# A change to a kernel

A Trainium2 kernel in raw Bass for eight cores. Each change is traced through the code before it is run; then its result is given, and at the end why.

## The inputs

From the reference program:

~~~python
kernel_name = 'mk_seq_preln_d1_jaxref_1024_203db6'
def setup_inputs(seed: int = 0):
    np.random.seed(seed)
    _w = jnp.asarray
    def _L0_attn_setup():
        import jax, jax.numpy as jnp
        import numpy as np
        from math import sqrt
        DIM = 1024
        RANK = 64
        B, T = (4, 4096)
        def _xavier(key, shape):
            fan_in, fan_out = (shape[1], shape[0])
            limit = sqrt(6.0 / (fan_in + fan_out))
            return jax.random.uniform(key, shape, jnp.float32, -limit, limit)
        key = jax.random.key(seed)
        kx, kq, kk, kv = jax.random.split(key, 4)
        return {'x': jax.random.normal(kx, (B, T, DIM), jnp.float32), 'Q': _xavier(kq, (RANK, DIM)), 'K': _xavier(kk, (RANK, DIM)), 'VO': _xavier(kv, (DIM, DIM))}
    _L0_attn_in = _L0_attn_setup()
    def _L0_ffn_setup():
        import jax, jax.numpy as jnp
        import numpy as np
        EPS = 1e-08
        key = jax.random.key(seed)
        kx, kw = jax.random.split(key)
        x = jax.random.normal(kx, (8, 4096, 1024), dtype=jnp.float32)
        weight = jax.random.normal(kw, (1024, 1024), dtype=jnp.float32) * (1.0 / np.sqrt(1024))
        return {'x': x, 'weight': weight}
    _L0_ffn_in = _L0_ffn_setup()
    _d = {
        "L0_attn_x": _L0_attn_in["x"],
        "L0_attn_Q": _L0_attn_in["Q"],
        "L0_attn_K": _L0_attn_in["K"],
        "L0_attn_VO": _L0_attn_in["VO"],
        "L0_ffn_weight": _L0_ffn_in["weight"],
    }
    _x0 = _d["L0_attn_x"]
    _d["L0_attn_x"] = jax.random.normal(jax.random.fold_in(jax.random.key(seed), 1), (4, 4096, 1024), dtype=_x0.dtype)
    del _x0
    return _d
~~~

## The kernel

This version passes the check below. Parts that the changes do not touch are left out, as marked.

~~~python
import numpy as np
import concourse.bass as bass
import concourse.mybir as mybir
from concourse.bass_utils import run_bass_kernel_spmd
from contextlib import ExitStack
F32 = mybir.dt.float32
BF16 = mybir.dt.bfloat16
AX = mybir.AxisListType.X
AF = mybir.ActivationFunctionType
OP = mybir.AluOpType
D = 1024
R = 64
DC = 8
NT = 32
NQ = 16
NG = 8
NB = 4
MAGIC = 12582912.0
S1_EARLY = [(t, j) for j in range(NG) for t in range(4)]
S1_LEAD = [(t, j) for t in range(4, 8) for j in range(NG)]
S1_LATE = [(t, j) for t in range(8, NQ) for j in range(NG)]
S1_ALL = S1_EARLY + S1_LEAD + S1_LATE
S1_BANK = [(2, 3, 6, 7)[s % 4] for s in range(len(S1_EARLY))]
S1_BANK += [4 + s % 4 for s in range(len(S1_LEAD))] + [5 + s % 3 for s in range(len(S1_LATE))]
S1_END = {}
for s, (t, j) in enumerate(S1_ALL):
    S1_END[t // 4] = s + 1
S1_LAG = 6
def s1_bank_free(s):
    return max([u + 1 for u in range(s) if S1_BANK[u] == S1_BANK[s]], default=0)
S1_STEPS = [[] for _ in range(NT + 1)]
for s, (t, j) in enumerate(S1_EARLY):
    S1_STEPS[min(4 * j + 5 + t, NT)].append(s)
def kq_evicted(g):
    return 0 if g < 0 else g + 1 + min(g + 1, NB)
def share(n_items, first, last, slot):
    if not first <= slot <= last:
        return range(0)
    k, n = slot - first, last - first + 1
    return range(n_items * k // n, n_items * (k + 1) // n)
def st_share(n, slot):
    return share(NT, 16, 31, slot) if n == 0 else share(NT, 2, 31, slot)
VO_SLOT = {(t // 4 + 1) * 32 + 8 * (t % 4) + 1: t for t in range(NQ - 4)}
RS_SLOT = {k + 3: t for k, t in VO_SLOT.items()}
AT_SLOT = {k + 7: t for k, t in VO_SLOT.items()}
FF_SLOT = {k + 11: t for k, t in VO_SLOT.items()}
LAST = 32 * NB
WABS_SLOT = {8 + j // 2: (j - 1, j) for j in range(1, DC, 2)}
WTOT_SLOT = 12
WQ_SLOT = {16 + 2 * j: j for j in range(DC)}
TL = NQ - 4
TAIL = [("T", 11), ("V", 12), ("F", 11), ("V", 13), ("V", 14), ("V", 15), ("T", 12), ("F", 12), ("T", 13), ("F", 13),
        ("T", 14), ("F", 14), ("T", 15), ("F", 15)]
PAIRS = [(k, "V", t, 4) for k, t in VO_SLOT.items()] + [(k, "F", t, 4) for k, t in FF_SLOT.items() if k < LAST]
PAIRS = [x[1:] for x in sorted(PAIRS)]
PAIRS += [("V", 12, 2), ("F", 11, 4), ("V", 13, 0), ("V", 14, 4), ("V", 15, 0), ("F", 12, 2), ("F", 13, 4),
          ("F", 14, 2), ("F", 15, 0)]
PAIR_OF = {(kind, t): b for kind, t, b in PAIRS}
def pair_before(kind, t):
    at = [x[:2] for x in PAIRS].index((kind, t))
    same = [x[:2] for x in PAIRS[:at] if x[2] == PAIRS[at][2]]
    return same[-1] if same else None
def build_nc():
    nc = bass.Bass("TRN2", target_bir_lowering=False, dynamic_dma_scratch_size=4096)
    xb = nc.dram_tensor("xb", [128 * NT, D], F32, kind="ExternalInput").ap()
    kq = nc.dram_tensor("kq", [128, DC * 128], F32, kind="ExternalInput").ap()
    vo = nc.dram_tensor("vo", [D, D], F32, kind="ExternalInput").ap()
    wt = nc.dram_tensor("wt", [D, D], F32, kind="ExternalInput").ap()
    y = nc.dram_tensor("y", [128 * NQ, D], F32, kind="ExternalOutput").ap()
    es = ExitStack()
    with es:
        def sb(name, shape, dt=F32):
            return es.enter_context(nc.sbuf_tensor(name, shape, dt))
        def sem(name):
            return es.enter_context(nc.semaphore(name))
        xn = sb("xn", [128, NT * 1024], BF16)
        PT = [sb("PT0", [128, NT * 512], BF16), sb("PT1", [128, NT * 512], BF16)]
        VOc = sb("VOc", [128, DC * 1024], BF16)
        wq = sb("wq", [128, DC * 1024], BF16)
        xkT = sb("xkT", [66, NT * 128], BF16)
        xqT = sb("xqT", [66, NQ * 128], BF16)
        OT = [sb(f"OT{p}", [128, DC * 512], BF16) for p in range(2)]
        hx = [sb(f"hx{p}", [128, D]) for p in range(2)]
        hn = sb("hn", [128, D])
        aq = [sb(f"aq{p}", [128, D], BF16) for p in range(2)]
        aqT = sb("aqT", [128, D], BF16)
        KQT = sb("KQT", [128, DC * 128], BF16)
        ident = sb("ident", [128, 128], BF16)
        ones32 = sb("ones32", [128, 32], BF16)
        onesf = sb("onesf", [128, 128])
# ... lines 91 to 96 left out
        nmr = sb("nmr", [128, NT])
        pmax = sb("pmax", [128, NQ * NG])
        nm = sb("nm", [128, NQ])
        HL = sb("HL", [128, 2 * NQ], BF16)
        ssum = sb("ssum", [128, 512])
        rinv = sb("rinv", [128, NQ])
        asum8 = sb("asum8", [128, 8])
# ... lines 104 to 106 left out
        PT1f = PT[1][:].bitcast(F32)
        xs = [PT1f[:, 1024 * p:1024 * (p + 1)] for p in range(8)]
        xnT = [PT[0][:, 8192 + 4096 * p:8192 + 4096 * (p + 1)] for p in range(2)]
        PT0f = PT[0][:].bitcast(F32)
        hxt = [PT0f[:, 1024 * r:1024 * (r + 1)] for r in range(4)]
        hnt = [PT0f[:, 1024 * r:1024 * (r + 1)] for r in range(4, 8)]
        aTt = [OT[0][:, 1024 * r:1024 * (r + 1)] for r in range(4)]
        def hx_of(t):
            return hx[t % 2][:] if t < TL else hxt[t - TL]
        def aT_of(t):
            return aqT[:] if t < TL else aTt[t - TL]
        pb = [es.enter_context(nc.psum_tensor(f"pb{k}", [128, 512], F32)) for k in range(8)]
# ... lines 119 to 122 left out
        d_r = [sem(f"d_r{p}") for p in range(2)]
        d_o = [sem(f"d_o{p}") for p in range(2)]
        d_t = [sem(f"d_t{r}") for r in range(4)]
        a_hn, v_sc, g_round, a_aq = sem("a_hn"), sem("v_sc"), sem("g_round"), sem("a_aq")
        g_init, g_scaled, g_clip, g_xn = sem("g_init"), sem("g_scaled"), sem("g_clip"), sem("g_xn")
        v_seq = sem("v_seq")
        v_mv, v_nmr, v_s1 = sem("v_mv"), sem("v_nmr"), sem("v_s1")
        a_ln, a_rstd, a_xn, a_xT, a_kq = sem("a_ln"), sem("a_rstd"), sem("a_xn"), sem("a_xT"), sem("a_kq")
        t_xT, t_kq, t_s1 = sem("t_xT"), sem("t_kq"), sem("t_s1")
        v_HL, t_rows, v_rows = sem("v_HL"), sem("t_rows"), sem("v_rows")
        t_st, a_exp, t_pv, a_ot = sem("t_st"), sem("a_exp"), sem("t_pv"), sem("a_ot")
        t_sum, v_ss, t_sr, v_rinv = sem("t_sum"), sem("v_ss"), sem("t_sr"), sem("v_rinv")
        a_wabs, v_wsum, t_wtot, v_ws, a_wq = (sem("a_wabs"), sem("v_wsum"), sem("t_wtot"), sem("v_ws"),
                                              sem("a_wq"))
# ... lines 137 to 148 left out
            def load(t):
                if t >= 2:
                    e.wait_ge(d_o[t % 2], 16 * (t // 2))
                e.dma_start(out=hx[t % 2][:], in_=xb[128 * t:128 * (t + 1), :]).then_inc(d_r[t % 2], 16)
# ... lines 153 to 167 left out
        def _(e):
# ... lines 169 to 181 left out
            for i in range(1, NT, 2):
                e.wait_ge(d_x[i % 8], 16 * (i // 8 + 1))
                e.wait_ge(a_rstd, i // 2 + 1)
                e.tensor_scalar(out=xn[:, 1024 * i:1024 * (i + 1)], in0=xs[i % 8], scalar1=mv[:, 2 * i:2 * i + 1],
                                scalar2=rstd[:, i:i + 1], op0=OP.subtract, op1=OP.mult).then_inc(g_xn, 1)
            e.dma_start(out=VOc[:].rearrange("p (c f) -> p c f", f=1024),
                        in_=vo.rearrange("(c p) f -> p c f", p=128)).then_inc(d_vo, 16)
            e.wait_ge(v_ws, 1)
            for j in range(DC):
                e.tensor_scalar(out=xs[j], in0=xs[j], scalar1=wst[:, 2:3], scalar2=MAGIC,
                                op0=OP.mult, op1=OP.add).then_inc(g_scaled, 1)
                e.wait_ge(g_scaled, j + 1)
                e.tensor_scalar(out=xs[j], in0=xs[j], scalar1=MAGIC + 1.0, scalar2=MAGIC - 1.0,
# ... lines 195 to 201 left out
        def _(e):
            done = [0]
            def own(inst):
                done[0] += 1
                inst.then_inc(v_seq, 1)
            def settle():
                e.wait_ge(v_seq, done[0])
            def half_stats(i, eh):
                p = 12 * (i % 2) + 6 * eh
                own(e.bn_stats(out=st6[:, p:p + 6], in_=xs[i % 8][:, 512 * eh:512 * eh + 512]))
                return done[0]
            def aggregate(i, after):
                p = 12 * (i % 2)
                e.wait_ge(v_seq, after)
                e.bn_aggr(out=mv[:, 2 * i:2 * i + 2], in_=st6[:, p:p + 12]).then_inc(v_mv, 1)
            def shift(k):
                c = slice(2 * k, 2 * k + 2)
                e.wait_ge(a_rstd, k + 1)
                e.scalar_tensor_tensor(out=nmr[:, c], in0=mv[:, 4 * k:4 * k + 4].rearrange("p (t two) -> p t two", two=2)[:, :, 0],
                                       scalar=-1.0, in1=rstd[:, c], op0=OP.mult, op1=OP.mult).then_inc(v_nmr, 1)
            def s1_max(s):
                t, j = S1_ALL[s]
                e.wait_ge(t_s1, s + 1)
                e.reduce_max(out=pmax[:, NG * t + j:NG * t + j + 1], in_=pb[S1_BANK[s]][:], axis=AX).then_inc(v_s1, 1)
            def negmax(n):
                e.wait_ge(v_s1, S1_END[n])
                own(e.tensor_reduce(out=nm[:, 4 * n:4 * n + 4],
                                    in_=pmax[:, 4 * NG * n:4 * NG * (n + 1)].rearrange("p (t j) -> p t j", j=NG),
                                    axis=AX, op=OP.max, negate=True))
                hl = HL[:, 8 * n:8 * n + 8].rearrange("p (t two) -> p t two", two=2)
                settle()
                own(e.tensor_copy(out=hl[:, :, 0], in_=nm[:, 4 * n:4 * n + 4]))
                settle()
                e.tensor_tensor(out=hl[:, :, 1], in0=nm[:, 4 * n:4 * n + 4], in1=hl[:, :, 0],
                                op=OP.subtract).then_inc(v_HL, 1)
            def rows(n):
                e.wait_ge(t_rows, n + 1)
                e.tensor_copy(out=xqT[64:66, 512 * n:512 * n + 512], in_=pb[7][64:66, :]).then_inc(v_rows, 1)
            both = 0
            for i in range(NT):
                e.wait_ge(d_x[i % 8], 16 * (i // 8 + 1))
# ... lines 243 to 250 left out
                if i >= S1_LAG:
                    for s in S1_STEPS[i - S1_LAG]:
                        s1_max(s)
            aggregate(NT - 1, both)
            shift(NT // 2 - 1)
            for now in S1_STEPS[NT - S1_LAG:]:
                for s in now:
                    s1_max(s)
            negmax(0)
            rows(0)
            def weight_scale():
                e.wait_ge(a_wabs, DC)
                e.reduce_sum(out=wst[:, 0:1], in_=asum8[:], axis=AX).then_inc(v_wsum, 1)
                e.wait_ge(t_wtot, 1)
                own(e.tensor_scalar(out=wst[:, 1:2], in0=pb[4][:, 0:1], scalar1=1.0 / (D * D), scalar2=1e-8,
                                    op0=OP.mult, op1=OP.add))
                settle()
                own(e.reciprocal(out=wst[:, 2:3], in_=wst[:, 1:2]))
                e.tensor_scalar_mul(out=wst[:, 3:4], in0=wst[:, 1:2], scalar1=1.0 / 127.0).then_inc(v_ws, 1)
                settle()
            def row_sums(n):
                e.wait_ge(t_sum, n + 1)
                e.tensor_copy(out=ssum[:], in_=pb[7][:]).then_inc(v_ss, 1)
            def row_inv(n):
                e.wait_ge(t_sr, n + 1)
                e.reciprocal(out=rinv[:, 4 * n:4 * n + 4], in_=pb[7][:, 0:4]).then_inc(v_rinv, 1)
            def chain(t):
                p = t % 2
# ... lines 279 to 346 left out
            def out_rows(t):
                h = hx_of(t)
                b = PAIR_OF["F", t]
                e.wait_ge(t_f, t + 1)
                for eh in range(2):
                    c = slice(512 * eh, 512 * eh + 512)
                    e.scalar_tensor_tensor(out=h[:, c], in0=pb[b + eh][:], scalar=tst[:, 8 * t + 7:8 * t + 8],
                                           in1=h[:, c], op0=OP.mult, op1=OP.add).then_inc(v_out, 1)
            for kb in range(NT):
                s1_max(S1_END[0] + kb)
            negmax(1)
            rows(1)
            for n in range(NB):
                for slot in range(8 if n == 0 else 0, 32):
                    k = 32 * n + slot
                    if n == 0:
                        for s in share(2 * NT, 10, 28, slot):
                            s1_max(S1_END[1] + s)
                        if slot == 29:
                            negmax(2)
                            negmax(3)
                        if slot == 31:
                            row_sums(0)
                    if k == WTOT_SLOT:
                        weight_scale()
                    if n >= 1 and slot == 0:
                        row_inv(n - 1)
                    if 1 <= n < 3 and slot == 1:
                        rows(n + 1)
                    if n >= 1 and slot == 4:
                        row_sums(n)
                    if k in VO_SLOT:
# ... lines 379 to 398 left out
        def _(e):
            def rstd_of(k):
                c = slice(2 * k, 2 * k + 2)
                e.wait_ge(v_mv, 2 * k + 2)
                e.activation(out=lnv[:, c], in_=mv[:, 4 * k:4 * k + 4].rearrange("p (t two) -> p t two", two=2)[:, :, 1],
                             func=AF.Ln, bias=eps[:, 0:1]).then_inc(a_ln, 1)
                e.wait_ge(a_ln, k + 1)
                e.activation(out=rstd[:, c], in_=lnv[:, c], func=AF.Exp, scale=-0.5).then_inc(a_rstd, 1)
            def normalise(i):
                e.wait_ge(v_nmr, i // 2 + 1)
                e.activation(out=xn[:, 1024 * i:1024 * (i + 1)], in_=xs[i % 8], func=AF.Identity,
                             bias=nmr[:, i:i + 1], scale=rstd[:, i:i + 1]).then_inc(a_xn, 1)
            def evict_xT(i):
                g, r = divmod(i, 4)
                e.wait_ge(t_xT, i + 1)
                if g >= 2:
                    e.wait_ge(t_kq, g - 1)
                e.copy(out=xnT[g % 2].rearrange("p (c f) -> p c f", f=512)[:, :, 128 * r:128 * r + 128],
                       in_=pbh[4 + i % 2].rearrange("p (c f) -> p c f", f=128)).then_inc(a_xT, 1)
            def evict_kq(g):
                e.wait_ge(t_kq, g + 1)
                e.copy(out=xkT[0:64, 512 * g:512 * g + 512], in_=pb[g % 2][0:64, :]).then_inc(a_kq, 1)
                if g < NB:
                    e.mul(out=xqT[0:64, 512 * g:512 * g + 512], in_=pb[g % 2][64:128, :],
                          mul=1.0 / 32.0).then_inc(a_kq, 1)
            e.wait_ge(g_init, 8)
            rstd_of(0)
            for i in range(NT):
                if i % 2 == 0 and i + 2 < NT:
# ... lines 428 to 431 left out
                    evict_xT(i - 1)
                if i >= 5 and i % 4 == 1:
                    evict_kq(i // 4 - 1)
            evict_xT(NT - 1)
            evict_kq(NG - 1)
            def exps(n, kb):
                e.wait_ge(t_st, NT * n + kb + 1)
                if n == 1 and kb % 4 == 0:
                    e.wait_ge(a_wq, kb // 4 + 1)
                if n >= 2 and kb == 0:
                    e.wait_ge(t_pv, DC * (n - 1))
                    e.wait_ge(t_sum, n - 1)
                e.activation(out=PT[n % 2][:, 512 * kb:512 * kb + 512], in_=pb[2 + kb % 2][:],
                             func=AF.Exp).then_inc(a_exp, 1)
            def evict_ot(n, c):
                e.wait_ge(t_pv, DC * n + c + 1)
                if n >= 2 and c == 0:
                    e.wait_ge(t_vo, 4 * (n - 1))
                e.copy(out=OT[n % 2][:, 512 * c:512 * c + 512], in_=pb[c % 2][:]).then_inc(a_ot, 1)
            def weight_abs(j):
                e.wait_ge(d_w[j], 16)
                if j:
                    e.wait_ge(a_wabs, j)
                e.activation(out=hn[:], in_=xs[j], func=AF.Abs, accum_out=asum8[:, j:j + 1]).then_inc(a_wabs, 1)
            def weight_quant(j):
                e.wait_ge(g_clip, j + 1)
                e.activation(out=wq[:, 1024 * j:1024 * (j + 1)], in_=xs[j], func=AF.Copy, bias=-MAGIC).then_inc(a_wq, 1)
            def rstd2(t):
                s = tst[:, 8 * t:8 * t + 8]
                e.wait_ge(v_mv2, t + 1)
                e.activation(out=s[:, 3:4], in_=s[:, 1:2], func=AF.Ln, bias=eps[:, 0:1]).then_inc(a_ln2, 1)
                e.wait_ge(a_ln2, t + 1)
                e.activation(out=s[:, 3:4], in_=s[:, 3:4], func=AF.Exp, scale=-0.5).then_inc(a_rstd2, 1)
            def evict_aT(t):
                e.wait_ge(t_aT, t + 1)
                if t < TL:
                    if t:
                        e.wait_ge(t_f, t)
                else:
                    e.wait_ge(t_vo, TL)
                e.copy(out=aT_of(t), in_=pbh[6]).then_inc(a_aT, 1)
            def rounded(t):
                e.wait_ge(g_round, t - TL + 1)
                e.wait_ge(t_aT, t - 1)
                e.activation(out=aq[t % 2][:], in_=hnt[t - TL], func=AF.Copy, bias=-MAGIC).then_inc(a_aq, 1)
            def centre(t):
                e.wait_ge(v_mv2, t + 1)
                e.activation(out=hnt[t - TL], in_=hxt[t - TL], func=AF.Identity, bias=tst[:, 8 * t:8 * t + 1],
                             scale=-1.0).then_inc(a_hn, 1)
            for kb in range(NT):
                exps(0, kb)
            evict_ot(0, 0)
            evict_ot(0, 1)
            for n in range(NB):
                for slot in range(8 if n == 0 else 0, 32):
                    k = 32 * n + slot
                    if slot % 4 == 3:
                        evict_ot(n, slot // 4)
                    if k in WQ_SLOT:
                        weight_quant(WQ_SLOT[k])
# ... lines 492 to 519 left out
        def _(e):
            def xpose(i):
                e.wait_ge((a_xn, g_xn)[i % 2], i // 2 + 1)
                if i >= 2:
                    e.wait_ge(a_xT, i - 1)
                for j in range(DC):
                    last = e.transpose(pbh[4 + i % 2][:, 128 * j:128 * j + 128],
                                       xn[:, 1024 * i + 128 * j:1024 * i + 128 * j + 128], ident[:])
                last.then_inc(t_xT, 1)
            def project(g):
                e.wait_ge(a_xT, 4 * g + 4)
                if g >= 2:
                    e.wait_ge(a_kq, kq_evicted(g - 2))
                for c in range(DC):
                    last = e.matmul(pb[g % 2][:], KQT[:, 128 * c:128 * c + 128], xnT[g % 2][:, 512 * c:512 * c + 512],
                                    start=(c == 0), stop=(c == DC - 1))
                last.then_inc(t_kq, 1)
            def s1(s):
                t, j = S1_ALL[s]
                e.wait_ge(a_kq, kq_evicted(max(t // 4, j)))
                if s1_bank_free(s):
                    e.wait_ge(v_s1, s1_bank_free(s))
                e.matmul(pb[S1_BANK[s]][:], xqT[0:66, 128 * t:128 * t + 128], xkT[0:66, 512 * j:512 * j + 512],
                         start=True, stop=True).then_inc(t_s1, 1)
            def rows(n):
                e.wait_ge(v_HL, n + 1)
                if n >= 2:
                    e.wait_ge(v_rinv, n - 1)
                for r in range(4):
                    t = 4 * n + r
                    last = e.matmul(pb[7][64:66, 128 * r:128 * r + 128], HL[:, 2 * t:2 * t + 2], ident[:],
                                    start=True, stop=True)
                last.then_inc(t_rows, 1)
            def st(n, kb):
                e.wait_ge(v_rows, n + 1)
                if NT * n + kb >= 2:
                    e.wait_ge(a_exp, NT * n + kb - 1)
                else:
                    e.wait_ge(v_s1, max(u + 1 for u in range(len(S1_EARLY)) if S1_BANK[u] == 2 + kb))
                e.matmul(pb[2 + kb % 2][:], xkT[0:66, 128 * kb:128 * kb + 128], xqT[0:66, 512 * n:512 * n + 512],
                         start=True, stop=True).then_inc(t_st, 1)
            def pv(n, c, kb):
                if kb == 0 and DC * n + c >= 2:
                    e.wait_ge(a_ot, DC * n + c - 1)
                if c < 1:
                    e.wait_ge(a_exp, NT * n + kb + 1)
                last = e.matmul(pb[c % 2][:], xn[:, 1024 * kb + 128 * c:1024 * kb + 128 * c + 128],
                                PT[n % 2][:, 512 * kb:512 * kb + 512], start=(kb == 0), stop=(kb == NT - 1))
                if kb == NT - 1:
                    last.then_inc(t_pv, 1)
            def sums(n):
                if n == 0:
                    e.wait_ge(v_s1, len(S1_ALL))
                elif n < 3:
                    e.wait_ge(v_rows, n + 2)
                else:
                    e.wait_ge(v_rinv, n)
                for r in range(8):
                    for q in range(4):
                        last = e.matmul(pb[7][32 * q:32 * q + 32, :], ones32[:],
                                        PT[n % 2][:, 512 * (4 * r + q):512 * (4 * r + q) + 512],
                                        start=(r == 0), stop=(r == 7))
                last.then_inc(t_sum, 1)
            def sum_rows(n):
                e.wait_ge(v_ss, n + 1)
                for r in range(4):
                    last = e.matmul(pb[7][:, r:r + 1], ssum[:, 128 * r:128 * r + 128], sel[:], start=True, stop=True)
                last.then_inc(t_sr, 1)
            def pair_free(kind, t):
                prev = pair_before(kind, t)
                if prev is None:
                    e.wait_ge(v_ws, 1)
                elif prev[0] == "V":
                    e.wait_ge(v_hop, 2 * prev[1] + 2)
                else:
                    e.wait_ge(v_out, 2 * prev[1] + 2)
            def proj_out(t):
# ... lines 597 to 599 left out
                if t == 0:
                    e.wait_ge(d_vo, 16)
                for c in range(DC):
                    e.wait_ge(a_ot, DC * n + c + 1)
                    for eh in range(2):
                        last = e.matmul(pb[b + eh][:], OT[n % 2][:, 512 * c + 128 * r:512 * c + 128 * r + 128],
                                        VOc[:, 1024 * c + 512 * eh:1024 * c + 512 * eh + 512],
                                        start=(c == 0), stop=(c == DC - 1))
                last.then_inc(t_vo, 1)
            def apose(t):
                if t < TL:
                    e.wait_ge(v_aq, t + 1)
                else:
                    e.wait_ge(a_aq, t - TL + 1)
                if t:
                    e.wait_ge(a_aT, t)
                for j in range(DC):
                    last = e.transpose(pbh[6][:, 128 * j:128 * j + 128], aq[t % 2][:, 128 * j:128 * j + 128], ident[:])
                last.then_inc(t_aT, 1)
            def ffn(t):
                b = PAIR_OF["F", t]
                e.wait_ge(a_aT, t + 1)
                if t == 0:
                    e.wait_ge(a_wq, DC)
                pair_free("F", t)
                for j in range(DC):
                    for oh in range(2):
                        last = e.matmul(pb[b + oh][:], aT_of(t)[:, 128 * j:128 * j + 128],
                                        wq[:, 1024 * j + 512 * oh:1024 * j + 512 * oh + 512],
                                        start=(j == 0), stop=(j == DC - 1))
                last.then_inc(t_f, 1)
# ... lines 631 to 635 left out
                    project(i // 4 - 1)
                for s in S1_STEPS[i]:
                    s1(s)
            project(NG - 1)
            for s in S1_STEPS[NT]:
                s1(s)
            rows(0)
            st(0, 0)
            st(0, 1)
            for kb in range(NT):
                pv(0, 0, kb)
                pv(0, 1, kb)
                if kb + 2 < NT:
                    st(0, kb + 2)
                s1(S1_END[0] + kb)
            for n in range(NB):
                for slot in range(8 if n == 0 else 0, 32):
                    k = 32 * n + slot
                    now = share(2 * NT, 10, 28, slot) if n == 0 else range(0)
                    for kb in range(8):
                        pv(n, slot // 4, 8 * (slot % 4) + kb)
                        if kb % 2 == 1 and kb // 2 < len(now):
                            s1(S1_END[1] + now[kb // 2])
                    if n == 0:
                        if slot == 9:
                            rows(1)
                            e.wait_ge(v_rows, 2)
                        if slot == 31:
                            sums(0)
                    if k == WTOT_SLOT:
                        e.wait_ge(v_wsum, 1)
                        e.matmul(pb[4][:, 0:1], onesf[:], wst[:, 0:1], start=True, stop=True).then_inc(t_wtot, 1)
                    if n >= 1 and slot == 0:
                        sum_rows(n - 1)
                    if 1 <= n < 3 and slot == 1:
                        rows(n + 1)
                    if n >= 1 and slot == 4:
                        sums(n)
                    if n + 1 < NB:
# ... lines 675 to 691 left out
_NC_CACHE = {}
def get_nc():
    if "nc" not in _NC_CACHE:
        _NC_CACHE["nc"] = build_nc()
    return _NC_CACHE["nc"]
# ... lines 697 to 719 left out
~~~

## The check

Each version is built for the chip and then run in the instruction-level simulator with its race detector on. The run must end, and the outputs must be finite and agree with the reference within bounds. A version can fail by a data race, a semaphore race, a deadlock, NaN or inf, wrong values, a read of memory that it has not written, or a refusal by the build. The simulator fills memory that was never written with NaN and refuses most reads of bytes that still belong to an earlier tile.

## Change 1, to the kernel above

~~~diff
--- before.py
+++ after.py
@@ -17,29 +17,44 @@
 NB = 4
 MAGIC = 12582912.0
 S1_EARLY = [(t, j) for j in range(NG) for t in range(4)]
-S1_LEAD = [(t, j) for t in range(4, 8) for j in range(NG)]
-S1_LATE = [(t, j) for t in range(8, NQ) for j in range(NG)]
-S1_ALL = S1_EARLY + S1_LEAD + S1_LATE
-S1_BANK = [(2, 3, 6, 7)[s % 4] for s in range(len(S1_EARLY))]
-S1_BANK += [4 + s % 4 for s in range(len(S1_LEAD))] + [5 + s % 3 for s in range(len(S1_LATE))]
+S1_LATE = [(t, j) for t in range(4, NQ) for j in range(NG)]
+S1_ALL = S1_EARLY + S1_LATE
+S1_LEAD = 20
+S1_BANK = [(2, 3, 6, 7)[s % 4] for s in range(12)] + [6 + s % 2 for s in range(20)]
+S1_BANK += [(4, 6, 7)[s % 3] for s in range(S1_LEAD)] + [5 + s % 3 for s in range(64 - S1_LEAD)] + [7] * 32
 S1_END = {}
 for s, (t, j) in enumerate(S1_ALL):
     S1_END[t // 4] = s + 1
-S1_LAG = 6
+S1_LAG = 5
+SPLIT = 12
+ROWS_STEP = 17
+ST_STEP = {18 + kb // 3: range(3 * (kb // 3), 3 * (kb // 3) + 3) for kb in range(SPLIT)}
+PV_STEP = {20 + r: range(3 * r, 3 * r + 3) for r in range(4)}
+PV_STEP.update({24 + r: range(12 + 8 * r, 20 + 8 * r) for r in range(8)})
+PV_REST = 76
 def s1_bank_free(s):
     return max([u + 1 for u in range(s) if S1_BANK[u] == S1_BANK[s]], default=0)
 S1_STEPS = [[] for _ in range(NT + 1)]
 for s, (t, j) in enumerate(S1_EARLY):
-    S1_STEPS[min(4 * j + 5 + t, NT)].append(s)
+    S1_STEPS[min(4 * j + 5 + (t // 2 if j < 3 else t), NT)].append(s)
 def kq_evicted(g):
-    return 0 if g < 0 else g + 1 + min(g + 1, NB)
+    return 0 if g < 0 else g + 2 + min(g + 1, NB)
 def share(n_items, first, last, slot):
     if not first <= slot <= last:
         return range(0)
     k, n = slot - first, last - first + 1
     return range(n_items * k // n, n_items * (k + 1) // n)
+def s1_share(n, slot):
+    if n == 0 and slot < 12:
+        return [len(S1_EARLY) + S1_LEAD + 3 * (slot - 8) + k for k in range(3)]
+    if n == 0:
+        return [len(S1_EARLY) + 32 + k for k in share(32, 12, 29, slot)]
+    late = [5, 6, 7, 8, 13, 14, 15, 16, 21, 22, 23, 24, 29, 30, 31]
+    if n == 1 and slot in late:
+        return [len(S1_EARLY) + 64 + k for k in share(32, 0, len(late) - 1, late.index(slot))]
+    return []
 def st_share(n, slot):
-    return share(NT, 16, 31, slot) if n == 0 else share(NT, 2, 31, slot)
+    return share(NT, 17, 31, slot) if n == 0 else share(NT, 2, 31, slot)
 VO_SLOT = {(t // 4 + 1) * 32 + 8 * (t % 4) + 1: t for t in range(NQ - 4)}
 RS_SLOT = {k + 3: t for k, t in VO_SLOT.items()}
 AT_SLOT = {k + 7: t for k, t in VO_SLOT.items()}
@@ -47,7 +62,7 @@
 LAST = 32 * NB
 WABS_SLOT = {8 + j // 2: (j - 1, j) for j in range(1, DC, 2)}
 WTOT_SLOT = 12
-WQ_SLOT = {16 + 2 * j: j for j in range(DC)}
+WQ_SLOT = {17 + 2 * j: j for j in range(DC)}
 TL = NQ - 4
 TAIL = [("T", 11), ("V", 12), ("F", 11), ("V", 13), ("V", 14), ("V", 15), ("T", 12), ("F", 12), ("T", 13), ("F", 13),
         ("T", 14), ("F", 14), ("T", 15), ("F", 15)]
@@ -97,6 +112,9 @@
         nmr = sb("nmr", [128, NT])
         pmax = sb("pmax", [128, NQ * NG])
         nm = sb("nm", [128, NQ])
+        nm1 = sb("nm1", [128, 4])
+        fdif = sb("fdif", [128, 4])
+        fexp = sb("fexp", [128, 4])
         HL = sb("HL", [128, 2 * NQ], BF16)
         ssum = sb("ssum", [128, 512])
         rinv = sb("rinv", [128, NQ])
@@ -107,10 +125,13 @@
         PT1f = PT[1][:].bitcast(F32)
         xs = [PT1f[:, 1024 * p:1024 * (p + 1)] for p in range(8)]
         xnT = [PT[0][:, 8192 + 4096 * p:8192 + 4096 * (p + 1)] for p in range(2)]
+        O1 = [wq[:].bitcast(F32)[:, 512 * c:512 * (c + 1)] for c in range(DC)]
+        factor = hn[:, 0:512]
         PT0f = PT[0][:].bitcast(F32)
         hxt = [PT0f[:, 1024 * r:1024 * (r + 1)] for r in range(4)]
         hnt = [PT0f[:, 1024 * r:1024 * (r + 1)] for r in range(4, 8)]
         aTt = [OT[0][:, 1024 * r:1024 * (r + 1)] for r in range(4)]
+        xq_of = [aqT[0:66, 0:512]] + [xqT[0:66, 512 * n:512 * n + 512] for n in range(1, NB)]
         def hx_of(t):
             return hx[t % 2][:] if t < TL else hxt[t - TL]
         def aT_of(t):
@@ -123,6 +144,8 @@
         d_r = [sem(f"d_r{p}") for p in range(2)]
         d_o = [sem(f"d_o{p}") for p in range(2)]
         d_t = [sem(f"d_t{r}") for r in range(4)]
+        t_o1, a_o1, g_o1, v_ot, v_fd, a_fx, v_D, t_F, a_F = (sem("t_o1"), sem("a_o1"), sem("g_o1"), sem("v_ot"), sem("v_fd"), sem("a_fx"),
+                                                       sem("v_D"), sem("t_F"), sem("a_F"))
         a_hn, v_sc, g_round, a_aq = sem("a_hn"), sem("v_sc"), sem("g_round"), sem("a_aq")
         g_init, g_scaled, g_clip, g_xn = sem("g_init"), sem("g_scaled"), sem("g_clip"), sem("g_xn")
         v_seq = sem("v_seq")
@@ -186,6 +209,10 @@
                                 scalar2=rstd[:, i:i + 1], op0=OP.subtract, op1=OP.mult).then_inc(g_xn, 1)
             e.dma_start(out=VOc[:].rearrange("p (c f) -> p c f", f=1024),
                         in_=vo.rearrange("(c p) f -> p c f", p=128)).then_inc(d_vo, 16)
+            e.wait_ge(a_F, 1)
+            for c in range(DC):
+                e.wait_ge(a_o1, c + 1)
+                e.tensor_tensor(out=O1[c], in0=O1[c], in1=factor, op=OP.mult).then_inc(g_o1, 1)
             e.wait_ge(v_ws, 1)
             for j in range(DC):
                 e.tensor_scalar(out=xs[j], in0=xs[j], scalar1=wst[:, 2:3], scalar2=MAGIC,
@@ -223,20 +250,38 @@
                 t, j = S1_ALL[s]
                 e.wait_ge(t_s1, s + 1)
                 e.reduce_max(out=pmax[:, NG * t + j:NG * t + j + 1], in_=pb[S1_BANK[s]][:], axis=AX).then_inc(v_s1, 1)
+            def high_low(n, src):
+                hl = HL[:, 8 * n:8 * n + 8].rearrange("p (t two) -> p t two", two=2)
+                settle()
+                own(e.tensor_copy(out=hl[:, :, 0], in_=src))
+                settle()
+                e.tensor_tensor(out=hl[:, :, 1], in0=src, in1=hl[:, :, 0], op=OP.subtract).then_inc(v_HL, 1)
             def negmax(n):
                 e.wait_ge(v_s1, S1_END[n])
                 own(e.tensor_reduce(out=nm[:, 4 * n:4 * n + 4],
                                     in_=pmax[:, 4 * NG * n:4 * NG * (n + 1)].rearrange("p (t j) -> p t j", j=NG),
                                     axis=AX, op=OP.max, negate=True))
-                hl = HL[:, 8 * n:8 * n + 8].rearrange("p (t two) -> p t two", two=2)
-                settle()
-                own(e.tensor_copy(out=hl[:, :, 0], in_=nm[:, 4 * n:4 * n + 4]))
-                settle()
-                e.tensor_tensor(out=hl[:, :, 1], in0=nm[:, 4 * n:4 * n + 4], in1=hl[:, :, 0],
-                                op=OP.subtract).then_inc(v_HL, 1)
-            def rows(n):
-                e.wait_ge(t_rows, n + 1)
-                e.tensor_copy(out=xqT[64:66, 512 * n:512 * n + 512], in_=pb[7][64:66, :]).then_inc(v_rows, 1)
+                high_low(n, nm[:, 4 * n:4 * n + 4])
+            def negmax_first():
+                e.wait_ge(v_s1, SPLIT)
+                own(e.tensor_reduce(out=nm1[:], in_=pmax[:, 0:4 * NG].rearrange("p (t j) -> p t j", j=NG)[:, :, 0:SPLIT // 4],
+                                    axis=AX, op=OP.max, negate=True))
+                high_low(0, nm1[:])
+            def rows(n, nth, bank):
+                e.wait_ge(t_rows, nth)
+                e.tensor_copy(out=xq_of[n][64:66, :], in_=pb[bank][64:66, :]).then_inc(v_rows, 1)
+            def factors():
+                e.tensor_tensor(out=fdif[:], in0=nm[:, 0:4], in1=nm1[:], op=OP.subtract).then_inc(v_fd, 1)
+            def factor_diagonals():
+                e.wait_ge(a_fx, 1)
+                for r in range(4):
+                    e.tensor_scalar(out=ssum[:, 128 * r:128 * r + 128], in0=ident[:], scalar1=fexp[:, r:r + 1],
+                                    scalar2=None, op0=OP.mult).then_inc(v_D, 1)
+            def join(c):
+                e.wait_ge(t_pv, c + 1)
+                e.wait_ge(g_o1, c + 1)
+                e.tensor_tensor(out=OT[0][:, 512 * c:512 * c + 512], in0=pb[c % 2][:], in1=O1[c],
+                                op=OP.add).then_inc(v_ot, 1)
             both = 0
             for i in range(NT):
                 e.wait_ge(d_x[i % 8], 16 * (i // 8 + 1))
@@ -251,13 +296,19 @@
                 if i >= S1_LAG:
                     for s in S1_STEPS[i - S1_LAG]:
                         s1_max(s)
+                        if s == SPLIT - 1:
+                            negmax_first()
+                if i == ROWS_STEP + S1_LAG:
+                    rows(0, 1, 0)
             aggregate(NT - 1, both)
             shift(NT // 2 - 1)
             for now in S1_STEPS[NT - S1_LAG:]:
                 for s in now:
                     s1_max(s)
             negmax(0)
-            rows(0)
+            factors()
+            rows(0, 2, 3)
+            factor_diagonals()
             def weight_scale():
                 e.wait_ge(a_wabs, DC)
                 e.reduce_sum(out=wst[:, 0:1], in_=asum8[:], axis=AX).then_inc(v_wsum, 1)
@@ -270,7 +321,12 @@
                 settle()
             def row_sums(n):
                 e.wait_ge(t_sum, n + 1)
-                e.tensor_copy(out=ssum[:], in_=pb[7][:]).then_inc(v_ss, 1)
+                if n == 0:
+                    own(e.tensor_tensor(out=ssum[:], in0=pb[6][:], in1=factor, op=OP.mult))
+                    settle()
+                    e.tensor_tensor(out=ssum[:], in0=pb[7][:], in1=ssum[:], op=OP.add).then_inc(v_ss, 1)
+                else:
+                    e.tensor_copy(out=ssum[:], in_=pb[7][:]).then_inc(v_ss, 1)
             def row_inv(n):
                 e.wait_ge(t_sr, n + 1)
                 e.reciprocal(out=rinv[:, 4 * n:4 * n + 4], in_=pb[7][:, 0:4]).then_inc(v_rinv, 1)
@@ -352,27 +408,35 @@
                     c = slice(512 * eh, 512 * eh + 512)
                     e.scalar_tensor_tensor(out=h[:, c], in0=pb[b + eh][:], scalar=tst[:, 8 * t + 7:8 * t + 8],
                                            in1=h[:, c], op0=OP.mult, op1=OP.add).then_inc(v_out, 1)
-            for kb in range(NT):
-                s1_max(S1_END[0] + kb)
-            negmax(1)
-            rows(1)
+            for k in range(S1_LEAD):
+                s1_max(len(S1_EARLY) + k)
+            join(0)
+            join(1)
             for n in range(NB):
                 for slot in range(8 if n == 0 else 0, 32):
                     k = 32 * n + slot
+                    if n < 2:
+                        for s in s1_share(n, slot):
+                            s1_max(s)
+                            if s + 1 == S1_END[1]:
+                                negmax(1)
                     if n == 0:
-                        for s in share(2 * NT, 10, 28, slot):
-                            s1_max(S1_END[1] + s)
-                        if slot == 29:
+                        if slot == 13:
+                            rows(1, 3, 4)
+                        if slot % 4 == 3 and slot >= 11:
+                            join(slot // 4)
+                        if slot == 30:
                             negmax(2)
-                            negmax(3)
                         if slot == 31:
                             row_sums(0)
+                    if k == 64:
+                        negmax(3)
                     if k == WTOT_SLOT:
                         weight_scale()
                     if n >= 1 and slot == 0:
                         row_inv(n - 1)
                     if 1 <= n < 3 and slot == 1:
-                        rows(n + 1)
+                        rows(n + 1, n + 3, 7)
                     if n >= 1 and slot == 4:
                         row_sums(n)
                     if k in VO_SLOT:
@@ -417,10 +481,24 @@
                        in_=pbh[4 + i % 2].rearrange("p (c f) -> p c f", f=128)).then_inc(a_xT, 1)
             def evict_kq(g):
                 e.wait_ge(t_kq, g + 1)
-                e.copy(out=xkT[0:64, 512 * g:512 * g + 512], in_=pb[g % 2][0:64, :]).then_inc(a_kq, 1)
+                e.copy(out=xkT[0:64, 512 * g:512 * g + 512], in_=pb[1][0:64, :]).then_inc(a_kq, 1)
                 if g < NB:
-                    e.mul(out=xqT[0:64, 512 * g:512 * g + 512], in_=pb[g % 2][64:128, :],
+                    e.mul(out=xqT[0:64, 512 * g:512 * g + 512], in_=pb[1][64:128, :],
                           mul=1.0 / 32.0).then_inc(a_kq, 1)
+                if g == 0:
+                    e.mul(out=aqT[0:64, 0:512], in_=pb[1][64:128, :], mul=1.0 / 32.0).then_inc(a_kq, 1)
+            def exps(n, kb):
+                e.wait_ge(t_st, NT * n + kb + 1)
+                if n == 1 and kb % 4 == 0:
+                    e.wait_ge(a_wq, kb // 4 + 1)
+                if n >= 2 and kb == 0:
+                    e.wait_ge(t_pv, DC * (n - 1))
+                    e.wait_ge(t_sum, n - 1)
+                e.activation(out=PT[n % 2][:, 512 * kb:512 * kb + 512], in_=pb[2 + kb % 2][:],
+                             func=AF.Exp).then_inc(a_exp, 1)
+            def evict_o1(c):
+                e.wait_ge(t_o1, c + 1)
+                e.copy(out=O1[c], in_=pb[0][:]).then_inc(a_o1, 1)
             e.wait_ge(g_init, 8)
             rstd_of(0)
             for i in range(NT):
@@ -432,17 +510,21 @@
                     evict_xT(i - 1)
                 if i >= 5 and i % 4 == 1:
                     evict_kq(i // 4 - 1)
+                for kb in ST_STEP.get(i - 1, []):
+                    exps(0, kb)
+                for u in PV_STEP.get(i - 1, []):
+                    if u % SPLIT == SPLIT - 1:
+                        evict_o1(u // SPLIT)
             evict_xT(NT - 1)
+            for u in PV_STEP[NT - 1]:
+                if u % SPLIT == SPLIT - 1:
+                    evict_o1(u // SPLIT)
             evict_kq(NG - 1)
-            def exps(n, kb):
-                e.wait_ge(t_st, NT * n + kb + 1)
-                if n == 1 and kb % 4 == 0:
-                    e.wait_ge(a_wq, kb // 4 + 1)
-                if n >= 2 and kb == 0:
-                    e.wait_ge(t_pv, DC * (n - 1))
-                    e.wait_ge(t_sum, n - 1)
-                e.activation(out=PT[n % 2][:, 512 * kb:512 * kb + 512], in_=pb[2 + kb % 2][:],
-                             func=AF.Exp).then_inc(a_exp, 1)
+            for u in range(PV_REST, SPLIT * DC):
+                if u % SPLIT == SPLIT - 1:
+                    evict_o1(u // SPLIT)
+            e.wait_ge(v_fd, 1)
+            e.activation(out=fexp[:], in_=fdif[:], func=AF.Exp).then_inc(a_fx, 1)
             def evict_ot(n, c):
                 e.wait_ge(t_pv, DC * n + c + 1)
                 if n >= 2 and c == 0:
@@ -452,9 +534,10 @@
                 e.wait_ge(d_w[j], 16)
                 if j:
                     e.wait_ge(a_wabs, j)
-                e.activation(out=hn[:], in_=xs[j], func=AF.Abs, accum_out=asum8[:, j:j + 1]).then_inc(a_wabs, 1)
+                e.activation(out=aq[0][:], in_=xs[j], func=AF.Abs, accum_out=asum8[:, j:j + 1]).then_inc(a_wabs, 1)
             def weight_quant(j):
                 e.wait_ge(g_clip, j + 1)
+                e.wait_ge(v_ot, j + 1)
                 e.activation(out=wq[:, 1024 * j:1024 * (j + 1)], in_=xs[j], func=AF.Copy, bias=-MAGIC).then_inc(a_wq, 1)
             def rstd2(t):
                 s = tst[:, 8 * t:8 * t + 8]
@@ -478,14 +561,16 @@
                 e.wait_ge(v_mv2, t + 1)
                 e.activation(out=hnt[t - TL], in_=hxt[t - TL], func=AF.Identity, bias=tst[:, 8 * t:8 * t + 1],
                              scale=-1.0).then_inc(a_hn, 1)
-            for kb in range(NT):
+            exps(0, SPLIT)
+            exps(0, SPLIT + 1)
+            e.wait_ge(t_F, 1)
+            e.copy(out=factor, in_=pb[5][:]).then_inc(a_F, 1)
+            for kb in range(SPLIT + 2, NT):
                 exps(0, kb)
-            evict_ot(0, 0)
-            evict_ot(0, 1)
             for n in range(NB):
                 for slot in range(8 if n == 0 else 0, 32):
                     k = 32 * n + slot
-                    if slot % 4 == 3:
+                    if n and slot % 4 == 3:
                         evict_ot(n, slot // 4)
                     if k in WQ_SLOT:
                         weight_quant(WQ_SLOT[k])
@@ -528,10 +613,10 @@
                 last.then_inc(t_xT, 1)
             def project(g):
                 e.wait_ge(a_xT, 4 * g + 4)
-                if g >= 2:
-                    e.wait_ge(a_kq, kq_evicted(g - 2))
+                if g >= 1:
+                    e.wait_ge(a_kq, kq_evicted(g - 1))
                 for c in range(DC):
-                    last = e.matmul(pb[g % 2][:], KQT[:, 128 * c:128 * c + 128], xnT[g % 2][:, 512 * c:512 * c + 512],
+                    last = e.matmul(pb[1][:], KQT[:, 128 * c:128 * c + 128], xnT[g % 2][:, 512 * c:512 * c + 512],
                                     start=(c == 0), stop=(c == DC - 1))
                 last.then_inc(t_kq, 1)
             def s1(s):
@@ -541,44 +626,72 @@
                     e.wait_ge(v_s1, s1_bank_free(s))
                 e.matmul(pb[S1_BANK[s]][:], xqT[0:66, 128 * t:128 * t + 128], xkT[0:66, 512 * j:512 * j + 512],
                          start=True, stop=True).then_inc(t_s1, 1)
-            def rows(n):
-                e.wait_ge(v_HL, n + 1)
-                if n >= 2:
-                    e.wait_ge(v_rinv, n - 1)
+            def rows(n, nth, bank):
+                e.wait_ge(v_HL, nth)
                 for r in range(4):
                     t = 4 * n + r
-                    last = e.matmul(pb[7][64:66, 128 * r:128 * r + 128], HL[:, 2 * t:2 * t + 2], ident[:],
+                    last = e.matmul(pb[bank][64:66, 128 * r:128 * r + 128], HL[:, 2 * t:2 * t + 2], ident[:],
                                     start=True, stop=True)
                 last.then_inc(t_rows, 1)
             def st(n, kb):
-                e.wait_ge(v_rows, n + 1)
+                if n:
+                    e.wait_ge(v_rows, n + 2)
+                else:
+                    e.wait_ge(v_rows, 1 if kb < SPLIT else 2)
                 if NT * n + kb >= 2:
                     e.wait_ge(a_exp, NT * n + kb - 1)
                 else:
-                    e.wait_ge(v_s1, max(u + 1 for u in range(len(S1_EARLY)) if S1_BANK[u] == 2 + kb))
-                e.matmul(pb[2 + kb % 2][:], xkT[0:66, 128 * kb:128 * kb + 128], xqT[0:66, 512 * n:512 * n + 512],
+                    e.wait_ge(v_s1, SPLIT)
+                e.matmul(pb[2 + kb % 2][:], xkT[0:66, 128 * kb:128 * kb + 128], xq_of[n],
                          start=True, stop=True).then_inc(t_st, 1)
+            def pv_first(u):
+                c, kb = divmod(u, SPLIT)
+                if kb == 0 and c:
+                    e.wait_ge(a_o1, c)
+                if c == 0:
+                    e.wait_ge(a_exp, kb + 1)
+                last = e.matmul(pb[0][:], xn[:, 1024 * kb + 128 * c:1024 * kb + 128 * c + 128],
+                                PT[0][:, 512 * kb:512 * kb + 512], start=(kb == 0), stop=(kb == SPLIT - 1))
+                if kb == SPLIT - 1:
+                    last.then_inc(t_o1, 1)
             def pv(n, c, kb):
-                if kb == 0 and DC * n + c >= 2:
-                    e.wait_ge(a_ot, DC * n + c - 1)
+                first = SPLIT if n == 0 else 0
+                if kb == first:
+                    if n == 0:
+                        if c == 0:
+                            e.wait_ge(a_o1, DC)
+                        elif c == 1:
+                            e.wait_ge(a_kq, kq_evicted(NG - 1))
+                        else:
+                            e.wait_ge(v_ot, c - 1)
+                    elif n == 1 and c < 2:
+                        e.wait_ge(v_ot, DC - 1 + c)
+                    else:
+                        e.wait_ge(a_ot, DC * (n - 1) + c - 1)
                 if c < 1:
                     e.wait_ge(a_exp, NT * n + kb + 1)
                 last = e.matmul(pb[c % 2][:], xn[:, 1024 * kb + 128 * c:1024 * kb + 128 * c + 128],
-                                PT[n % 2][:, 512 * kb:512 * kb + 512], start=(kb == 0), stop=(kb == NT - 1))
+                                PT[n % 2][:, 512 * kb:512 * kb + 512], start=(kb == first), stop=(kb == NT - 1))
                 if kb == NT - 1:
                     last.then_inc(t_pv, 1)
             def sums(n):
                 if n == 0:
-                    e.wait_ge(v_s1, len(S1_ALL))
+                    e.wait_ge(v_s1, S1_END[2])
+                    for r in range(SPLIT // 4):
+                        for q in range(4):
+                            e.matmul(pb[6][32 * q:32 * q + 32, :], ones32[:],
+                                     PT[0][:, 512 * (4 * r + q):512 * (4 * r + q) + 512],
+                                     start=(r == 0), stop=(r == SPLIT // 4 - 1))
                 elif n < 3:
-                    e.wait_ge(v_rows, n + 2)
+                    e.wait_ge(v_rows, n + 3)
                 else:
                     e.wait_ge(v_rinv, n)
-                for r in range(8):
+                first = SPLIT // 4 if n == 0 else 0
+                for r in range(first, 8):
                     for q in range(4):
                         last = e.matmul(pb[7][32 * q:32 * q + 32, :], ones32[:],
                                         PT[n % 2][:, 512 * (4 * r + q):512 * (4 * r + q) + 512],
-                                        start=(r == 0), stop=(r == 7))
+                                        start=(r == first), stop=(r == 7))
                 last.then_inc(t_sum, 1)
             def sum_rows(n):
                 e.wait_ge(v_ss, n + 1)
@@ -600,7 +713,10 @@
                 if t == 0:
                     e.wait_ge(d_vo, 16)
                 for c in range(DC):
-                    e.wait_ge(a_ot, DC * n + c + 1)
+                    if n == 0:
+                        e.wait_ge(v_ot, c + 1)
+                    else:
+                        e.wait_ge(a_ot, DC * (n - 1) + c + 1)
                     for eh in range(2):
                         last = e.matmul(pb[b + eh][:], OT[n % 2][:, 512 * c + 128 * r:512 * c + 128 * r + 128],
                                         VOc[:, 1024 * c + 512 * eh:1024 * c + 512 * eh + 512],
@@ -636,30 +752,50 @@
                     project(i // 4 - 1)
                 for s in S1_STEPS[i]:
                     s1(s)
+                if i == ROWS_STEP:
+                    rows(0, 1, 0)
+                for kb in ST_STEP.get(i, []):
+                    st(0, kb)
+                for u in PV_STEP.get(i, []):
+                    pv_first(u)
             project(NG - 1)
+            for u in range(PV_REST, PV_REST + 8):
+                pv_first(u)
             for s in S1_STEPS[NT]:
                 s1(s)
-            rows(0)
-            st(0, 0)
-            st(0, 1)
-            for kb in range(NT):
+            for u in range(PV_REST + 8, SPLIT * DC):
+                pv_first(u)
+            rows(0, 2, 3)
+            st(0, SPLIT)
+            st(0, SPLIT + 1)
+            for kb in range(SPLIT, NT):
                 pv(0, 0, kb)
                 pv(0, 1, kb)
+                if kb == SPLIT + 1:
+                    e.wait_ge(v_D, 4)
+                    e.matmul(pb[5][:], onesf[:], ssum[:], start=True, stop=True).then_inc(t_F, 1)
                 if kb + 2 < NT:
                     st(0, kb + 2)
-                s1(S1_END[0] + kb)
+                s1(len(S1_EARLY) + kb - SPLIT)
+            e.wait_ge(a_F, 1)
             for n in range(NB):
                 for slot in range(8 if n == 0 else 0, 32):
                     k = 32 * n + slot
-                    now = share(2 * NT, 10, 28, slot) if n == 0 else range(0)
-                    for kb in range(8):
-                        pv(n, slot // 4, 8 * (slot % 4) + kb)
-                        if kb % 2 == 1 and kb // 2 < len(now):
-                            s1(S1_END[1] + now[kb // 2])
+                    now = s1_share(n, slot)
                     if n == 0:
-                        if slot == 9:
-                            rows(1)
-                            e.wait_ge(v_rows, 2)
+                        mine = range(SPLIT + 5 * (slot % 4), SPLIT + 5 * (slot % 4) + 5)
+                    else:
+                        mine = range(8 * (slot % 4), 8 * (slot % 4) + 8)
+                    for at, kb in enumerate(mine):
+                        pv(n, slot // 4, kb)
+                        if at % 2 == 1 and at // 2 < len(now):
+                            s1(now[at // 2])
+                    for s in now[len(mine) // 2:]:
+                        s1(s)
+                    if n == 0:
+                        if slot == 13:
+                            e.wait_ge(v_ws, 1)
+                            rows(1, 3, 4)
                         if slot == 31:
                             sums(0)
                     if k == WTOT_SLOT:
@@ -668,7 +804,8 @@
                     if n >= 1 and slot == 0:
                         sum_rows(n - 1)
                     if 1 <= n < 3 and slot == 1:
-                        rows(n + 1)
+                        e.wait_ge(v_rinv, n)
+                        rows(n + 1, n + 3, 7)
                     if n >= 1 and slot == 4:
                         sums(n)
                     if n + 1 < NB:
~~~

### Trace

1. The hunks in order.
 - Constants: `S1_LAG` 5, `SPLIT` 12, new step tables, and S1 banks with `[7] * 32` at the end. `kq_evicted` gains 1, `s1_share` is added, and `st_share`/`WQ_SLOT` shift.
 - Buffers: `nm1`, `fdif`, `fexp`; `O1` over `wq`; `factor` over `hn`; `xq_of[0]` in `aqT`. Nine semaphores.
 - GpSimd: multiplies `O1[c]` by `factor`.
 - Vector: `negmax_first`, two-pass `rows`, `factors`, `factor_diagonals`, `join`, new `row_sums(0)`, and S1 maxima moved into n=1.
 - Scalar: `evict_kq` on pb1 with a third write, early `exps`, `evict_o1`, factor copy, `weight_abs` to `aq[0]`, a `v_ot` wait in `weight_quant`.
 - TensorE: `project` in pb1, `pv_first` in pb0, changed waits in `rows`, `st`, `pv`, `sums`, `proj_out`, and the new schedule.

2. S1 counts. Banks: 12+20+20+44+32 = 128, and `S1_ALL` has 32+96 = 128. `S1_END` is 32, 64, 96, 128. The lead loop kb=12..31 issues s=32..51; n=0 slots 8..11 issue 52..63; slots 12..29 issue 64..95; n=1's fifteen late slots issue 96..127. Vector consumes the same numbers. Counts agree.

3. `kq_evicted`. Group 0 now makes three increments (xkT, xqT, aqT), groups 1..3 two, groups 4..7 one. kq_evicted(0) = 0+2+1 = 3 and kq_evicted(7) = 9+4 = 13 = 3+6+4. `project(g)` waits for kq_evicted(g-1) before reusing pb1, which closes that bank.

4. First-pass rows. s=8..11 issue at steps 13, 13, 14, 14; Vector reads s=11 at i=19 and `negmax_first` raises `v_HL` to 1. TensorE waits for it at i=17, and Vector waits `t_rows` 1 at i=22. Is there a cycle? Vector at 19 needs TensorE only through step 14, so none. HL[:, 0:8] is rewritten by `negmax(0)` only after Vector passed `t_rows` 1. The second write of `aqT` rows 64:66 waits `t_rows` 2, after st(0,0..11) on TensorE; the Trainium skill states that matmuls complete in program order.

5. Early PV. Exps for kb<12 write PT0 columns 0..6143, while `xnT` starts at 8192: disjoint. At step 25, u=24 waits `a_o1` 2, which Scalar gives at i=26 after `v_mv` 30; Vector can reach i=30 with s1 of step 25, issued before u=24. At step 28, u=48 waits `a_o1` 4, given by Scalar at i=29 after `evict_kq(6)`. That needs `project(6)`, whose guarding condition is left out. Were it issued only at step 29 this would deadlock; at step 28 it is free. The S1 schedule (j first used at step 4j+5) and Scalar's habit of trailing by one step suit step 28, but the line is unseen, so it stays a side risk. At step 31, u=72 waits `a_o1` 6; Scalar evicts u=71 before `evict_kq(7)`, so that place closes.

6. Factor path. fdif = nm - nm1 = max1 - max, so fexp is at most 1. `settle()` in `high_low` covers `nm` and `nm1` before `factors()`. Diagonals in `ssum` times `onesf` put fexp[m,r] in every partition of pb5, columns 128r+m. pb5's transposes are finished, since `project(7)` waited `a_xT` 32. Bank 5 next holds S1 at s=52, after `e.wait_ge(a_F, 1)`. exps(0,13) precedes the `t_F` wait on Scalar, and pv(0,·,13) needs only that one: no cycle.

7. `O1` and `join`. GpSimd waits `a_F` and `a_o1`, all operands in SBUF; `join` takes one PSUM input and one SBUF input. pv(0,2) waits `v_ot` 1, pv(0,3) waits 2, pv(1,0) waits 7, pv(1,1) waits 8, pv(1,2) waits `a_ot` 1. Each is the previous reader of that bank. `weight_quant(j)` waits `v_ot` j+1 before overwriting O1[j]. These close.

8. Bank 4 in n=0. `rows(1, 3, 4)` waits `v_ws` 1, after Vector's read of the total. Vector's `v_HL` 3 follows maxima through s=63, including all bank-4 ones. `sums(0)` waits `v_s1` 96 before writing pb6 and pb7. Row sums for kb 0..11 go to pb6, are scaled and added: values agree.

9. Bank 7 in n=1. In order TensorE does: slot 0 `sum_rows(0)`; slot 1 `rows(2, 4, 7)` after `v_rinv` 1; slot 4 `sums(1)` after `e.wait_ge(v_rows, n + 3)` = 4, then `t_sum` becomes 2. Vector answers with `e.tensor_copy(out=ssum[:], in_=pb[7][:])`, whose completion is `v_ss` 2.
 Slot 5 is the first entry of `late`: share(32,0,14,0) = 0..1, so s=96 and 97. s=96 has bank 7. Does its write wait for that copy? `s1` waits on `a_kq` (9, long met) and `s1_bank_free(96)`. The last earlier bank-7 index is 32+20+41 = 93, so the wait is `v_s1` 94, met in n=0.
 pv(1,1,8) and pv(1,1,9) before it carry no wait. st(2,·) waits on `v_rows` 4, earlier than the copy on Vector, and on `a_exp`, a Scalar semaphore. In the printed lines `v_ss` 2 is awaited only by `sum_rows(1)`, at n=2 slot 0. Thus nothing printed orders s=96's write to pb7 after Vector's read of the row sums.

10. Could the hidden tail of slot 4 order it? The slot tables put proj_out(0) at k=33, apose at k=40 and ffn at k=44; slot 4 is k=36, so none of these is scheduled on TensorE there. The Trainium skill gives a TensorE write and a VectorE read of one bank and quadrant at once as a `PSUM_COLLISION`; its rule is to guard PSUM with semaphores by bank. This access has no guard.

11. End of n=1. s=127 is issued to pb7 in slot 31. At n=2 slot 0, `sum_rows(1)` waits only `v_ss` 2, then writes pb[7][:, 0:4]. Vector's `s1_max(127)` signals `v_s1` 128, which `sum_rows` does not await. pv(2,0) waits `a_ot` 7 and `a_exp`, both from Scalar. `rows(3, 5, 7)` does wait, but only at slot 1. This is a second unordered write against a Vector read of the same bank.

12. Other waits in n=1: s=97 onward each waits for the preceding bank-7 max, since `s1_bank_free(97)` = 97. `negmax(3)` at k=64 follows s=127 on Vector. proj_out's renumbered `a_ot` values match evictions from n=1. No further fault shows.

13. Weighing. The strongest finding is s=96 overwriting pb7 while the slot-4 copy of row sums is unordered with it; `sum_rows(1)` against `s1_max(127)` repeats it. The build has no evident objection. The step-28 wait could deadlock earlier only if the unseen project condition is unfavourable. The forecast is a data race on PSUM bank 7.

Verdict before the run: it fails with a data race (chance of passing: 7 in 100).

### Result

The version deadlocked.

~~~text
DeadlockException: Deadlock detected!
simulate(): machine quiescent with 5 timeline(s) still parked — deadlock:
  Core 0: ACT waits for an instruction of its own.
  Core 0: ACT is stuck at I-1703 (EventSemaphore, just before kernel.py:497): a_wq (Sem170) is 4 and must be >= 5. ACT I-1707 (Activation, kernel.py:541) would add 1, but comes 4 instructions after this wait, on the same engine; 3 more instructions would add to it.
  Core 0: DVE is stuck at I-751 (EventSemaphore, just before kernel.py:252): t_s1 (Sem154) is 88 and must be >= 89. PE I-3172 (Matmult, kernel.py:627) would add 1, but comes 6 instructions after I-3166, where PE is stuck; 39 more instructions would add to it.
  Core 0: PE is stuck at I-3166 (EventSemaphore, just before kernel.py:645): a_exp (Sem159) is 48 and must be >= 49. ACT I-1704 (Activation, kernel.py:497) would add 1, but comes 1 instruction after I-1703, where ACT is stuck; 79 more instructions would add to it.
  Core 0: SP is stuck at I-120 (EventSemaphore, just before kernel.py:185): v_out (Sem180) is 0 and must be >= 2. DVE I-860 (TensorScalarPtr, kernel.py:409) would add 1, but comes 109 instructions after I-751, where DVE is stuck; 31 more instructions would add to it.
  Core 0: PL is stuck at I-287 (EventSemaphore, just before kernel.py:226): v_sc (Sem136) is 0 and must be >= 1. DVE I-1271 (TensorScalarPtr, kernel.py:400) would add 1, but comes 520 instructions after I-751, where DVE is stuck; 3 more instructions would add to it.
~~~

## Trying a fix

ACT stops in `exps(1, 16)`: `a_wq` is 4 and must be 5. `share(NT, 17, 31, slot)` puts kb=14..16 in slot 24, but `17 + 2 * j` puts `weight_quant(4)` in slot 25, behind that wait. PE's `st(1, 18)` then lacks `a_exp` 49, and DVE lacks `t_s1` 89. kb=20, 24 and 28 (slots 26, 28, 30) likewise precede quantisations 5, 6 and 7. The two shifted tables disagree. Each quantisation must precede exponential 4j; deriving `WQ_SLOT` from `st_share` supplies this and keeps the score schedule. Steps 9 and 11 also found two unguarded uses of pb7: S1 item 96 needs `v_ss` 2, and `sum_rows(1)` needs `v_s1` 128.

~~~diff
--- before.py
+++ after.py
@@ -63,5 +63,5 @@
 WABS_SLOT = {8 + j // 2: (j - 1, j) for j in range(1, DC, 2)}
 WTOT_SLOT = 12
-WQ_SLOT = {17 + 2 * j: j for j in range(DC)}
+WQ_SLOT = {next(k for k in range(17, 32) if 4 * j in st_share(0, k)): j for j in range(DC)}
 TL = NQ - 4
 TAIL = [("T", 11), ("V", 12), ("F", 11), ("V", 13), ("V", 14), ("V", 15), ("T", 12), ("F", 12), ("T", 13), ("F", 13),
@@ -623,4 +623,6 @@
                 t, j = S1_ALL[s]
                 e.wait_ge(a_kq, kq_evicted(max(t // 4, j)))
+                if s == S1_END[2]:
+                    e.wait_ge(v_ss, 2)
                 if s1_bank_free(s):
                     e.wait_ge(v_s1, s1_bank_free(s))
@@ -696,4 +698,6 @@
             def sum_rows(n):
                 e.wait_ge(v_ss, n + 1)
+                if n == 1:
+                    e.wait_ge(v_s1, len(S1_ALL))
                 for r in range(4):
                     last = e.matmul(pb[7][:, r:r + 1], ssum[:, 128 * r:128 * r + 128], sel[:], start=True, stop=True)
~~~

The quantisation slots become 17, 19, 21, 23, 24, 26, 28 and 30. The tightest is 30: `weight_quant(7)` waits for `join(7)`, whose last products PE issues in slot 31, but PE reaches them needing only `exps(1, 26)` from slot 29. The bank-7 waits name Vector work that comes before or with maxima PE already awaits, so they add no cycle. A pass is likely; a hidden buffer reuse could still race. Chance of passing: 77 in 100.

The patched version passed the check.

The run confirms that the derived `WQ_SLOT` removes the circular wait in ScalarE's queue, a cure that keeps the change; it was not run on a chip. The lines that issue a slot's next exponentials are left out; that they follow `weight_quant` within the slot is inferred from the pass, since block 4j and quantisation j now share a slot. By the printed waits both bank-7 hunks are needed, but no run tested either alone.

## Why change 1 failed

Where one in-order queue holds both a wait and an increment that the wait needs, the increment must come first. Here `weight_quant(j)` must come before `exps(1, 4 * j)`. The rule rests on the code and on the Trainium skill's PSUM page, which gives ScalarE a strict FIFO queue; a chip would hang too. Before the change, two blocks per slot from slot 16 put block 4j in slot 16+2j, the same slot as `weight_quant(j)`.

The trace in hindsight. Step 1 recorded "`st_share`/`WQ_SLOT` shift" and nothing returned to it. Step 7 checked `weight_quant` only against `v_ot` and `O1`. Step 12 looked at n=1 and closed with "No further fault shows", without the `a_wq` wait that `exps(1, kb)` meets during n=0. Evaluating the two printed formulas for j=0 to 4 gives slots 17, 19, 21, 23 for both, then 24 against 25.

Step 13 therefore ranked the bank-7 race first, though it lies in n=1 and this stop in n=0 is certain. The step-28 side risk of step 5 did not occur, since the run passed it.

The first run ended before the accesses of steps 9 and 11. By the printed waits both stand unordered in the failing version. The patched version orders them with waits for `v_ss` 2 and `v_s1` 128, so its pass does not show what the detector would say without them.

To carry over. When a change moves two slot tables whose producer and consumer share one in-order engine queue, evaluate both tables for every index and confirm that each increment is issued before the wait that needs it.
